# A change to a kernel

A Trainium2 kernel in raw Bass for eight cores. Each change is traced through the code before it is run; then its result is given, and at the end why.

## The inputs

From the reference program:

~~~python
kernel_name = 'mk_recurrent_d1_jaxref_1024_4f5734'
def setup_inputs(seed: int = 0):
    np.random.seed(seed)
    _w = jnp.asarray
    def _L0_attn_setup():
        import jax, jax.numpy as jnp
        import numpy as np
        B, S, D, H = (4, 4096, 1024, 16)
        DH = D // H
        key = jax.random.key(seed)
        ks = jax.random.split(key, 6)
        std = 0.02
        return {'hidden_states': jax.random.normal(ks[0], (B, S, D), jnp.float32), 'Wq': jax.random.normal(ks[1], (D, D), jnp.float32) * std, 'bq': jnp.zeros((D,), jnp.float32), 'Wqa': jax.random.normal(ks[2], (D, H), jnp.float32) * std, 'bqa': jnp.zeros((H,), jnp.float32), 'Wk': jax.random.normal(ks[3], (D, D), jnp.float32) * std, 'bk': jnp.zeros((D,), jnp.float32), 'Wka': jax.random.normal(ks[4], (D, H), jnp.float32) * std, 'bka': jnp.zeros((H,), jnp.float32), 'Wt': jax.random.normal(ks[5], (D, D), jnp.float32) * std, 'bt': jnp.zeros((D,), jnp.float32)}
    _L0_attn_in = _L0_attn_setup()
    def _L0_ffn_setup():
        import jax, jax.numpy as jnp
        import numpy as np
        import math
        BETA = 0.9
        THRESHOLD = 1.0
        NUM_STEPS = 5
        ALPHA = 2.0
        @jax.custom_vjp
        def spike_fn(u):
            return (u > 0).astype(u.dtype)
        def _spike_fwd(u):
            return (spike_fn(u), u)
        def _spike_bwd(u, g):
            s = jnp.pi / 2.0 * ALPHA * u
            return (g * (ALPHA / 2.0) / (1.0 + s * s),)
        spike_fn.defvjp(_spike_fwd, _spike_bwd)
        key = jax.random.key(seed)
        k1, k2, k3 = jax.random.split(key, 3)
        n_embd = 1024
        x = jax.random.normal(k1, (4, 2048, n_embd), dtype=jnp.float32)
        W_fc = jax.random.normal(k2, (4 * n_embd, n_embd), dtype=jnp.float32) / math.sqrt(n_embd)
        W_proj = jax.random.normal(k3, (n_embd, 4 * n_embd), dtype=jnp.float32) / math.sqrt(4 * n_embd)
        return {'x': x, 'W_fc': W_fc, 'W_proj': W_proj}
    _L0_ffn_in = _L0_ffn_setup()
    _d = {
        "L0_attn_hidden_states": _L0_attn_in["hidden_states"],
        "L0_attn_Wq": _L0_attn_in["Wq"],
        "L0_attn_bq": _L0_attn_in["bq"],
        "L0_attn_Wqa": _L0_attn_in["Wqa"],
        "L0_attn_bqa": _L0_attn_in["bqa"],
        "L0_attn_Wk": _L0_attn_in["Wk"],
        "L0_attn_bk": _L0_attn_in["bk"],
        "L0_attn_Wka": _L0_attn_in["Wka"],
        "L0_attn_bka": _L0_attn_in["bka"],
        "L0_attn_Wt": _L0_attn_in["Wt"],
        "L0_attn_bt": _L0_attn_in["bt"],
        "L0_ffn_W_fc": _L0_ffn_in["W_fc"],
        "L0_ffn_W_proj": _L0_ffn_in["W_proj"],
    }
    _x0 = _d["L0_attn_hidden_states"]
    _d["L0_attn_hidden_states"] = jax.random.normal(jax.random.fold_in(jax.random.key(seed), 1), (8, 4096, 1024), dtype=_x0.dtype)
    del _x0
    return _d
~~~

## The kernel

This version passes the check below. Parts that the changes do not touch are left out, as marked.

~~~python
import numpy as np
import ml_dtypes
from contextlib import ExitStack
import concourse.bass as bass
import concourse.mybir as mybir
from concourse.bass_utils import run_bass_kernel_spmd
F32 = mybir.dt.float32
BF16 = mybir.dt.bfloat16
AF = mybir.ActivationFunctionType
ALU = mybir.AluOpType
AX = mybir.AxisListType
S, D, H, DH, CH = 4096, 1024, 16, 64, 8
# ... lines 13 to 18 left out
NB, T0 = 16, 256
NT = 32
NJ = 32
# ... lines 22 to 25 left out
NSTG = 8
NPIECE = 64
# ... lines 28 to 42 left out
BN_AT = {prep_slot(m) + t: 2 * m + t for m in range(4, NB) for t in range(2)}
RSTD_AT = {prep_slot(m) + 1 + t: 2 * m + t for m in range(4, NB) for t in range(2)}
NORM_AT = {prep_slot(m) + 2 + t: 2 * m + t for m in range(4, NB) for t in range(2)}
TR_AT = {prep_slot(m) + 5 + cp: (m, cp) for m in range(4, NB) for cp in range(4)}
XT_STORE_AT = {prep_slot(m) + 4: m for m in range(4, NB)}
# ... lines 48 to 70 stand in the diff
    return {n: i + 1 for i, n in enumerate(names)}
def stage(t, names):
    return [f"{t}_{n}" for n in names]
PET = counts(["wqa", "rowq", "bcq"] + stage("q", ["mt", "bc", "den", "ptr"] + [f"ex{f}" for f in range(CH)])
             + ["wkb", "rowk", "bck"] + stage("k", ["mt", "bc", "den", "ptr"] + [f"ex{f}" for f in range(CH)]))
TTS = [f"tt{f}{nh}" for f in range(CH) for nh in range(2)]
DVT = counts(["wqa", "rowq", "bcq"] + stage("q", ["rm", "mx", "dg", "sub", "rd", "ptt", "pbf0", "pbf1"] + TTS + ["sum", "b"])
# ... lines 78 to 83 stand in the diff
    Wfc_d = nc.dram_tensor("Wfc", [8, 4, 128, D], F32, kind="ExternalInput")
    Wpr_d = nc.dram_tensor("Wproj", [NJ, 128, D], F32, kind="ExternalInput")
    WqkT_d = nc.dram_tensor("WqkT", [16, 128, D], F32, kind="ExternalInput")
    Wt_d = nc.dram_tensor("Wt", [4, 128, 2 * D], F32, kind="ExternalInput")
    Wa_d = nc.dram_tensor("Wa", [128, 256], F32, kind="ExternalInput")
    bcol_d = nc.dram_tensor("bcol", [128, 24], F32, kind="ExternalInput")
    ba_d = nc.dram_tensor("ba", [1, 32], F32, kind="ExternalInput")
    out_d = nc.dram_tensor("out", [S, D], F32, kind="ExternalOutput")
    xn_d = nc.dram_tensor("xn_scratch", [NB, 128, CH * T0], BF16, kind="Internal")
    xtm_d = nc.dram_tensor("xtm_scratch", [NB, 128, 2 * D], BF16, kind="Internal")
    cnt_d = nc.dram_tensor("cnt_scratch", [NT, 128, D], BF16, kind="Internal")
    I128_d = nc.inline_tensor(np.eye(128, dtype=ml_dtypes.bfloat16), "ident128")
# ... lines 96 to 99 left out
    with ExitStack() as ctx:
        e = ctx.enter_context
        AB1 = e(nc.sbuf_tensor("AB1", [128, 32768], BF16))
        AB2 = e(nc.sbuf_tensor("AB2", [128, 32768], BF16))
        HR = e(nc.sbuf_tensor("HR", [128, 16384], BF16))
        XNF = e(nc.sbuf_tensor("XNF", [128, 4096], BF16))
        XNP = e(nc.sbuf_tensor("XNP", [128, 2048], BF16))
        XT = e(nc.sbuf_tensor("XT", [128, 2048], BF16))
        XS = e(nc.sbuf_tensor("XS", [128, 1024], F32))
        X = e(nc.sbuf_tensor("X", [128, 2048], F32))
        YS = e(nc.sbuf_tensor("YS", [128, 2048], F32))
        RBH = e(nc.sbuf_tensor("RBH", [128, 1024], F32))
        CNT = e(nc.sbuf_tensor("CNT", [128, 2048], BF16))
        SC = e(nc.sbuf_tensor("SC", [128, 512], F32))
        I128 = e(nc.sbuf_tensor("I128", [128, 128], BF16))
        WAB = e(nc.sbuf_tensor("WAB", [128, 256], BF16))
        WXA = e(nc.sbuf_tensor("WXA", [128, 128], BF16))
        ONES = e(nc.sbuf_tensor("ONES", [128, 128], BF16))
        SMF = e(nc.sbuf_tensor("SMF", [128, 96], F32))
        SMB = e(nc.sbuf_tensor("SMB", [128, 104], BF16))
        PS = [e(nc.psum_tensor(f"PS{i}", [128, 512], F32)) for i in range(8)]
        sem = {n: e(nc.semaphore(n)) for n in DMA_SEMS + ENG_SEMS}
# ... lines 122 to 129 left out
        CNTF = CNT[:].bitcast(F32)
        XTF = XT[:].bitcast(F32)
        XNPF = XNP[:].bitcast(F32)
        XNF512 = XNF[:].rearrange("p (b c t) -> p c b t", b=2, c=CH)
        XB = X[:].bitcast(BF16)
        XSB = XS[:].bitcast(BF16)
        LNS, BCOL, SUM = SMF[:, 0:32], SMF[:, 32:56], SMF[:, 56:72]
        PQ, PK, MX, CEPS = SMF[:, 72:80], SMF[:, 80:88], SMF[0:16, 88:90], SMF[:, 90:91]
        RBC = SUM
        BCB, RM = SMB[:, 0:24], SMB[:, 24:40]
        DIAG, ROWA, BAB = SMB[0:16, 40:56], SMB[0:1, 56:72], SMB[0:1, 72:104]
        WA, WB = WAB[:, 0:128], WAB[:, 128:256]
        EM = XB[0:16, 0:1024]
# ... lines 143 to 147 left out
        CROW = XSB[0:1, 0:1024]
        CB = XS[:]
        FT = HR[:, 6144:8192].bitcast(F32)
        CROW2 = XNF[0:1, 0:1024]
        def ind(t, k):
            i = 5 * (t - 30) + k
            return AB1[:, i * 1024:(i + 1) * 1024]
# ... lines 155 to 161 stand in the diff
        def pr_dst(i):
            return AB2[:, i * 1024:(i + 1) * 1024]
        def h_slot(j):
            return HR[:, j * 512:(j + 1) * 512]
# ... lines 166 to 180 stand in the diff
            return xnf(m) if m < 4 else XNP[:]
        def kxn(m):
            return XSB if m % 2 == 0 else XNP[:]
        def h2_slot(g):
            return H2[:, (g % 4) * 256:(g % 4) * 256 + 256]
        def cnt_slot(t):
            return CNT[:, (t % 2) * 1024:(t % 2) * 1024 + 1024]
        def stat(gt, i, n=1):
            return LNS[:, (gt % 2) * 16 + i:(gt % 2) * 16 + i + n]
        def pkw_slot(eb):
            return XT if eb % 2 == 0 else XNP
# ... lines 192 to 194 left out
            return HR[:, 4096 + (t % 2) * 1024:4096 + (t % 2) * 1024 + 1024]
        def gate(t):
            return (XT if t % 2 == 0 else XNP)[:].bitcast(F32)
# ... lines 198 to 208 stand in the diff
                    if p == 0:
                        sp.wait_ge(sem["st_xn"], 16 * (NB - 4))
                        sp.wait_ge(sem["st_xt"], 16 * (NB - 4))
                        sp.wait_ge(sem["qsc"], NB)
                        sp.wait_ge(sem["wqc"], 16)
                        sp.wait_ge(sem["tr"], 4 * NB)
                    else:
                        sp.wait_ge(sem["ksc"], NB)
                i, c = xtm_use(p, t)
                if t >= 6:
                    sp.wait_ge(sem["pool"], n - 5)
                sp.dma_start(XTM[i], xtm_d[t // 2][:, (t % 2) * 1024:(t % 2) * 1024 + 1024]).then_inc(
# ... lines 221 to 257 stand in the diff
                    sp.wait_ge(sem["st_xn"], 16 * (b - 2))
# ... lines 259 to 264 stand in the diff
                if g in WQ_AT:
                    for i in range(*WQ_AT[g]):
                        if i >= 3:
                            sp.wait_ge(sem["wqc"], i - 2)
# ... lines 269 to 275 stand in the diff
                    sp.wait_ge(sem["wqc"], i)
                    if i == 8:
                        sp.wait_ge(sem["qsc"], 4)
                    sp.dma_start(XS[:], WqkT_d[i]).then_inc(sem["lw2"], 16)
                if g in (76, 91):
                    m = 0 if g == 76 else 1
                    if m == 0:
# ... lines 283 to 289 stand in the diff
                    sp.dma_start(EM, MASK_d.ap()).then_inc(sem["le"], 16)
                for p, s0 in ((0, SQ0), (1, SK0)):
                    if s0 + 1 <= g < s0 + 33:
                        load_xtm(p, g - s0 - 1)
                if g + 5 in KSC_AT:
# ... lines 295 to 297 left out
                    else:
                        sp.wait_ge(sem["ksc"], m - 1)
                    sp.dma_start(kxn(m), xn_d[m]).then_inc(sem[f"lk{m % 2}"], 16)
# ... lines 301 to 306 left out
                    sp.dma_start(X[:], Wt_d[eb]).then_inc(sem["lwt"], 16)
# ... lines 308 to 321 left out
        def load_final(sp, t):
# ... lines 323 to 325 left out
            if t % 2 == 0:
                if t >= 4:
                    sp.wait_ge(sem["fmm"], 2 * (t - 2))
                sp.dma_start(final_xn(t // 2), xn_d[t // 2]).then_inc(sem[f"lx{(t // 2) % 2}"], 16)
# ... lines 330 to 336 left out
            sp.dma_start(x_slot(t), x_d[t * 128:(t + 1) * 128, :]).then_inc(sem[f"xf{t % 2}"], 16)
# ... lines 338 to 340 left out
        def pool_prog(po):
            def xt_store(m):
                po.wait_ge(sem["norm"], 2 * m + 2)
                if m > 4:
                    po.wait_ge(sem["st_xt"], 16 * (m - 4))
                po.dma_start(xtm_d[m], XT[:]).then_inc(sem["st_xt"], 16)
            def xn_store(m):
                po.wait_ge(sem["trev"], 4 * m + 4)
                if m > 4:
                    po.wait_ge(sem["st_xn"], 16 * (m - 4))
                po.dma_start(xn_d[m], xn_out(m)).then_inc(sem["st_xn"], 16)
            def first_cnt_store(p):
                t = FIRST_ORDER[p]
                po.wait_ge(sem["spk"], 5 * (p + 1))
                po.dma_start(cnt_d[t], cnt_slot(t)).then_inc(sem[f"st_cnt{t % 2}"], 16)
            def cnt_store(b, t):
                po.wait_ge(sem["spk"], 10 * b + 5 * (t + 1))
                po.dma_start(cnt_d[2 * b + t], cnt_slot(t)).then_inc(sem[f"st_cnt{t}"], 16)
            def out_store(t):
                po.wait_ge(sem["fadd"], t + 1)
                po.dma_start(out_d[t * 128:(t + 1) * 128, :], x_slot(t)).then_inc(sem[f"so{t % 2}"], 16)
# ... lines 362 to 370 stand in the diff
                    for i in range(*WQ_AT[g - 3]):
                        if i == 0:
                            po.wait_ge(sem["ymm"], NJ)
                        po.wait_ge(sem[f"lw{i % 3}"], 16 * (i // 3 + 1))
                        po.tensor_copy(HR[:, i * 1024:(i + 1) * 1024], STGQ[i % 3]).then_inc(sem["wqc"], 1)
                if g - 3 in WK_AT:
                    i = WK_AT[g - 3]
                    if i == 8:
                        po.wait_ge(sem["spk"], 10)
                    po.wait_ge(sem["lw2"], 16 * (i - 5))
                    po.tensor_copy(HR[:, i * 1024:(i + 1) * 1024], XS[:]).then_inc(sem["wqc"], 1)
# ... lines 382 to 391 left out
            po.wait_ge(sem["tmul"], 2)
            po.wait_ge(sem["xf0"], 16 * (NT // 2))
            po.tensor_tensor(x_slot(30), x_slot(30), gate(30), ALU.add).then_inc(sem["tadd_p"], 1)
            po.wait_ge(sem["so0"], 16 * (NT // 2 - 1))
# ... lines 396 to 411 stand in the diff
                        ins = pe.matmul(bank[:, ci * 256 + t * 128:ci * 256 + (t + 1) * 128],
                                        xt_slot(2 * m + t)[:, c * 128:(c + 1) * 128], I128[:], start=True, stop=True)
                ins.then_inc(sem["tr"], 1)
            def fc_cols(j, c):
                w = (j // 4) * 4096 + c * 512 + (j % 4) * 128
                return AB1[:, w:w + 128]
# ... lines 418 to 447 stand in the diff
                    pe.wait_ge(sem["yev_d" if j else "yev_a"], 1)
                for c in range(CH):
                    ins = pe.matmul(PS[4 + j % 2][:, 0:256], fc_cols(j, c),
                                    xnf(b)[:, c * 256:(c + 1) * 256], start=(c == 0), stop=(c == 7))
                ins.then_inc(sem["hmm"], 1)
            def ymm(g):
                b, j = g // NJ, g % NJ
                pe.wait_ge(sem["sqr"], g - NJ + 1)
                h2 = h2_slot(g)
                for t in range(2):
                    for nh in range(2):
                        if j == 0:
                            pe.wait_ge(sem["yev_d" if nh else "yev_a"], 2 + t if b == 2 else 2 * b - 1 + t)
                        ins = pe.matmul(PS[2 * t + nh][:], h2[:, t * 128:(t + 1) * 128],
                                        AB2[:, j * 1024 + nh * 512:j * 1024 + (nh + 1) * 512],
                                        start=(j == 0), stop=(j == NJ - 1))
                ins.then_inc(sem["ymm"], 1)
            def weight_scores(wbase, acol, dc):
                for fc in range(CH):
                    w = wbase + fc * 1024 + dc * 128
                    ins = pe.matmul(PS[6][:, dc * 16:(dc + 1) * 16], HR[:, w:w + 128],
# ... lines 469 to 479 left out
            def scores(bank, xn):
                for t in range(2):
                    o = PS[bank][:, t * 16:(t + 1) * 16]
                    for c in range(CH):
                        ins = pe.matmul(o, xn[:, c * 256 + t * 128:c * 256 + t * 128 + 128],
                                        WXA[:, c * 16:(c + 1) * 16], start=(c == 0), stop=(c == 7))
                return ins
            def q_scores(m):
# ... lines 488 to 496 stand in the diff
                    pe.wait_ge(sem["qsev"], QSC_ORDER.index(m))
                scores(6, qxn(m)).then_inc(sem["qsc"], 1)
            def k_scores(m):
                pe.wait_ge(sem[f"lk{m % 2}"], 16 * (m // 2 + 1))
                pe.wait_ge(sem["dvt"], DVT["bck"])
                if m >= 2:
                    pe.wait_ge(sem["ksev"], m - 1)
                scores(6 + m % 2, kxn(m)).then_inc(sem["ksc"], 1)
            def soft_max(p):
                pe.wait_ge(sem["dvt"], DVT[p + "_rm"])
                pe.matmul(PS[6][0:16, 0:128], RM, I128[:], start=True, stop=True).then_inc(sem["pet"], 1)
            def soft_spread(p):
                pe.wait_ge(sem["dvt"], DVT[p + "_dg"])
                pe.matmul(PS[6][:, 128:144], ONES[0:16, :], DIAG, start=True, stop=True).then_inc(sem["pet"], 1)
# ... lines 511 to 517 stand in the diff
                ins.then_inc(sem["pet"], 1)
            def pool_tile(p, t):
# ... lines 520 to 523 left out
                for c in range(CH):
                    ins = pe.matmul(PS[6][:, c * 16:(c + 1) * 16], XTM[i][:, c * 128:(c + 1) * 128],
                                    ENT[:, t * 16:(t + 1) * 16], start=(t == 0 and c == 0),
                                    stop=(t == NT - 1 and c == 7))
                ins.then_inc(sem["pool"], 1)
            def pool_turn(p):
                pe.wait_ge(sem["dvt"], DVT[p + "_ptt"])
                for c in range(CH):
                    ins = pe.matmul(PS[6 + c // 4][0:16, (c % 4) * 128:(c % 4) * 128 + 128],
                                    WXA[:, c * 16:(c + 1) * 16], I128[:], start=True, stop=True)
                ins.then_inc(sem["pet"], 1)
            def expand(p, fc):
                if fc == 0:
                    pe.wait_ge(sem["dvt"], DVT[p + "_pbf1"])
                    pe.wait_ge(sem["le"], 16)
                else:
                    pe.wait_ge(sem["dvt"], DVT[f"{p}_tt{fc - 1}1"])
                for nh in range(2):
                    ins = pe.matmul(PS[6 + nh][:], EM[:, fc * 128:(fc + 1) * 128],
                                    PBF[:, nh * 512:(nh + 1) * 512], start=True, stop=True)
                ins.then_inc(sem["pet"], 1)
            def m_unit(u):
# ... lines 546 to 551 left out
                if i < 8:
# ... lines 553 to 556 left out
                    for e2 in range(2):
                        w = (2 * eb + e2) * 1024 + i * 128
                        ins = pe.matmul(o[:, e2 * 128:(e2 + 1) * 128], HR[:, w:w + 128], I128[:],
                                        start=False, stop=(e2 == 1))
                else:
# ... lines 562 to 564 left out
                    for e2 in range(2):
                        for bc in (0, 16):
                            col = bc + 2 * eb + e2
                            ins = pe.matmul(o[:, e2 * 128:(e2 + 1) * 128], BCB[:, col:col + 1], I128[:],
                                            start=False, stop=(e2 == 1 and bc == 16))
                ins.then_inc(sem["mmu"], 1)
            def final(k):
                t, nh = k // 2, k % 2
                bank = PS[6 + nh if k < 62 else 4 + nh]
# ... lines 574 to 578 left out
                    pe.wait_ge(sem["relu"], NC)
# ... lines 580 to 582 left out
                for c in range(CH):
                    ins = pe.matmul(bank[:], xn[:, c * 256 + (t % 2) * 128:c * 256 + (t % 2) * 128 + 128],
                              HR[:, 8192 + c * 1024 + nh * 512:8192 + c * 1024 + nh * 512 + 512],
                              start=(c == 0), stop=(c == 7 and k < 60))
                if k >= 60:
                    pe.wait_ge(sem["crow"], 1)
                    ins = pe.matmul(bank[:], ONES[0:1, :], CROW2[:, nh * 512:(nh + 1) * 512], start=False, stop=True)
                ins.then_inc(sem["fmm"], 1)
            def count_sum(t):
                for k in range(5):
                    pe.wait_ge(sem["ind"], 5 * (t - 30) + k + 1)
                    for nh in range(2):
                        ins = pe.matmul(PS[2 * (t - 30) + nh][:], I128[:], ind(t, k)[:, nh * 512:(nh + 1) * 512],
                                        start=(k == 0), stop=(k == 4))
                        if k == 4:
                            ins.then_inc(sem["csum"], 1)
# ... lines 599 to 603 left out
            pe.wait_ge(sem["li"], 16)
            for m in range(2):
                for cp in range(4):
                    transposes(m, cp)
            for j in range(NJ):
# ... lines 609 to 616 stand in the diff
                if g in TR_AT:
                    transposes(*TR_AT[g])
                if WQA0 <= g < WQA0 + 4:
                    if g == WQA0:
                        pe.wait_ge(sem["wqc"], 8)
                        pe.wait_ge(sem["bias"], 5)
                        pe.wait_ge(sem["yev_a"], 4)
                    weight_scores(0, 0, 2 * (g - WQA0))
                    ins = weight_scores(0, 0, 2 * (g - WQA0) + 1)
                    if g == WQA0 + 3:
                        ins.then_inc(sem["pet"], 1)
# ... lines 628 to 647 left out
                if WKB0 <= g < WKB0 + 4:
                    if g == WKB0:
                        pe.wait_ge(sem["wqc"], 16)
                        pe.wait_ge(sem["dvt"], DVT["wb"])
                    weight_scores(8192, 128, 2 * (g - WKB0))
                    ins = weight_scores(8192, 128, 2 * (g - WKB0) + 1)
# ... lines 654 to 664 left out
                if g >= G0 + LAG:
                    ymm(g - LAG)
            for g in range(NG - LAG, NG):
                ymm(g)
# ... lines 669 to 672 left out
        def act_prog(ac):
            def rstd(gt):
                ac.wait_ge(sem["bn"], 3 * gt + 3)
                ac.activation(stat(gt, 14), stat(gt, 13), AF.Ln, bias=CEPS).then_inc(sem["rstd"], 1)
                ac.wait_ge(sem["rstd"], 2 * gt + 1)
                ac.activation(stat(gt, 15), stat(gt, 14), AF.Exp, scale=-0.5).then_inc(sem["rstd"], 1)
# ... lines 679 to 699 stand in the diff
                        ac.wait_ge(sem["y0"], i + 1)
                    else:
                        ac.wait_ge(sem["ymm"], NJ)
                    ac.copy(y_slot(t)[:, 0:512], PS[2 * t][:]).then_inc(sem["yev_a"], 1)
            def y_evac(b):
                ac.wait_ge(sem["ymm"], NJ * b)
                ac.wait_ge(sem["spk"], 10 * b)
                for t in range(2):
                    ac.copy(YS[:, t * 1024:t * 1024 + 512], PS[2 * t][:]).then_inc(sem["yev_a"], 1)
# ... lines 709 to 711 left out
            def m_evac(u):
# ... lines 713 to 719 left out
                else:
                    ac.copy(CROW[:, eb * 256:(eb + 1) * 256], PS[6 + u % 2][0:1, 0:256]).then_inc(sem["mev"], 1)
            def bias_row_out():
                ac.wait_ge(sem["cbm"], 2)
                for nh in range(2):
                    ac.copy(CB[:, nh * 512:(nh + 1) * 512], PS[6 + nh][:]).then_inc(sem["cbev"], 1)
            def silu(t):
# ... lines 727 to 732 left out
                if t < 2:
                    ac.wait_ge(sem["mmu"], 36)
# ... lines 735 to 761 stand in the diff
                ac.wait_ge(sem["sqr"], g - NJ - 1)
                ac.wait_ge(sem["hmm"], g - NJ + 1)
                ac.activation(RB[:, (g % 2) * 256:(g % 2) * 256 + 256], PS[4 + j % 2][:, 0:256],
                              AF.Relu).then_inc(sem["relu"], 1)
                if b > 2 and j == LAG - 1:
                    y_evac(b - 1)
                if g in RSTD_AT:
                    rstd(RSTD_AT[g])
                if g in TR_AT:
                    tr_evac(*TR_AT[g])
# ... lines 772 to 781 left out
                if g == NG - NJ + 6:
                    ac.wait_ge(sem["hmm"], NC - NJ)
                    ac.copy(CROW2, CB[0:1, :]).then_inc(sem["crow"], 1)
            y_evac(NB - 1)
            for t in (30, 31):
                ac.wait_ge(sem["fadd"], t - 1)
                for nh in range(2):
                    ac.wait_ge(sem["csum"], 2 * (t - 30) + nh + 1)
                    ac.activation(gate(t)[:, nh * 512:(nh + 1) * 512], PS[2 * (t - 30) + nh][:], AF.Silu,
# ... lines 791 to 797 stand in the diff
                    ve.bn_stats(stat(gt, 6 * hf, 6), prep_x(gt)[:, hf * 512:(hf + 1) * 512]).then_inc(sem["bn"], 1)
                ve.wait_ge(sem["bn"], 3 * gt + 2)
                ve.bn_aggr(stat(gt, 12, 2), stat(gt, 0, 12)).then_inc(sem["bn"], 1)
# ... lines 801 to 816 stand in the diff
                        ve.wait_ge(sem["y0"], i + 1)
                    else:
                        ve.wait_ge(sem["ymm"], NJ)
                    ve.tensor_copy(y_slot(t)[:, 512:1024], PS[2 * t + 1][:]).then_inc(sem["yev_d"], 1)
            def y_evac(b):
                ve.wait_ge(sem["ymm"], NJ * b)
                ve.wait_ge(sem["spk"], 10 * b)
                for t in range(2):
                    ve.tensor_copy(YS[:, t * 1024 + 512:(t + 1) * 1024], PS[2 * t + 1][:]).then_inc(sem["yev_d"], 1)
            def first_spike(i):
                p, k = i // 5, i % 5
                t = FIRST_ORDER[p]
                yt, cs = y_slot(t), cnt_slot(t)
                if k == 0:
# ... lines 831 to 836 stand in the diff
                else:
                    ve.wait_ge(sem["spk"], i)
                    ve.scalar_tensor_tensor(cs, yt, TAUS[k], cs, ALU.is_gt, ALU.add).then_inc(sem["spk"], 1)
            def spike(b, i):
                t, k = i // 5, i % 5
                yt, cs = YS[:, t * 1024:(t + 1) * 1024], cnt_slot(t)
# ... lines 843 to 912 left out
                    ve.wait_ge(sem["lwt"], 16 * (eb + 1))
# ... lines 914 to 933 left out
            def final_add(t):
                ve.wait_ge(sem["fmul"], 2 * t + 2)
                ve.wait_ge(sem[f"xf{t % 2}"], 16 * (t // 2 + 1))
                ve.tensor_add(x_slot(t), gate(t), x_slot(t)).then_inc(sem["fadd"], 1)
            ve.memset(CEPS, EPS).then_inc(sem["bias"], 1)
            ve.memset(ONES[:], 1.0).then_inc(sem["bias"], 1)
            ln_stats(0)
            ln_stats(1)
            ln_norm(0)
            ln_norm(1)
            ln_stats(2)
# ... lines 945 to 950 stand in the diff
            ve.tensor_copy(BCB, BCOL).then_inc(sem["bias"], 1)
            for j in range(NJ):
                ve.wait_ge(sem["relu"], j + 1)
                rr = RBH[:, (j % 2) * 512:(j % 2) * 512 + 512]
                ve.tensor_mul(h_slot(j), rr, rr).then_inc(sem["sqr"], 1)
                if j in BN1_AT:
# ... lines 957 to 962 stand in the diff
                if g >= G0 + 4:
                    ve.wait_ge(sem["ymm"], g - NJ - 3)
                ve.wait_ge(sem["relu"], g - NJ + 1)
# ... lines 966 to 971 left out
                if g in BN_AT:
                    ln_stats(BN_AT[g])
                if g in NORM_AT:
                    ln_norm(NORM_AT[g])
# ... lines 976 to 985 left out
                    ve.wait_ge(sem["qsc"], QSC_ORDER.index(m) + 1)
                    if m == 2:
                        ve.wait_ge(sem["dvt"], DVT["bcq"])
                    scores_out(m, 6).then_inc(sem["qsev"], 1)
# ... lines 990 to 1012 left out
                    ve.wait_ge(sem["ksc"], m + 1)
                    if m == 0:
                        ve.wait_ge(sem["dvt"], DVT["bck"])
                    scores_out(m, 6 + m % 2).then_inc(sem["ksev"], 1)
# ... lines 1017 to 1025 left out
            ve.wait_ge(sem["hmm"], NC)
# ... lines 1027 to 1076 left out
~~~

## The check

Each version is built for the chip and then run in the instruction-level simulator with its race detector on. The run must end, and the outputs must be finite and agree with the reference within bounds. A version can fail by a data race, a semaphore race, a deadlock, NaN or inf, wrong values, a read of memory that it has not written, or a refusal by the build. The simulator fills memory that was never written with NaN and refuses most reads of bytes that still belong to an earlier tile.

## Change 1, to the kernel above

~~~diff
--- before.py
+++ after.py
@@ -48,23 +48,24 @@
 XN_STORE_AT = {prep_slot(m) + 9: m for m in range(4, NB)}
 WQ_AT = {64: (0, 3), 68: (3, 6), 72: (6, 8)}
 WK_AT = {WK0 + 3 * i: 8 + i for i in range(8)}
-BN1_AT = {2: 4, 4: 5, 12: 6, 14: 7}
-NORM1_AT = {6: 4, 7: 5, 17: 6, 18: 7}
+BN1_AT = {20: 4, 21: 5, 31: 6}
+NORM1_AT = {23: 4, 24: 5}
+TR1_AT = {26 + cp: (2, cp) for cp in range(4)}
+NSPLIT = 4
 FIRST_ORDER = (2, 3, 0, 1)
 SPIKE1_AT = {G0 + 2 + i + i // 2: i for i in range(20)}
 CNT1_AT = {G0 + 4 + (5 * p + 4) * 3 // 2: p for p in range(4)}
-TR1_AT = {9: (2, 0), 10: (2, 1), 11: (2, 2), 12: (2, 3), 20: (3, 0), 21: (3, 1), 22: (3, 2), 23: (3, 3)}
 QSC_ORDER = (2, 3, 0, 1) + tuple(range(4, NB))
 QSC_AT = {88: 2, 90: 3, 92: 0, 96: 1} | {prep_slot(m) + 11: m for m in range(4, NB)}
 KSC_AT = {KSC0 + 2 * m: m for m in range(NB)}
 M_AT = {M0 + u: u for u in range(36)}
 FINAL_AT = {final_slot(k): k for k in range(60)}
 SILU_AT = {final_slot(2 * t) - (2 if t < 28 else 3): t for t in range(30)}
-DMA_SEMS = (["li", "lc", "x0", "x1", "x2", "x3"] + [f"w{i}" for i in range(NSTG)]
-            + ["lw0", "lw1", "lw2", "lq", "le", "lk0", "lk1", "lwt", "lf0", "lf1", "st_f0", "st_f1", "st_f2", "st_f3", "st_xn", "st_xt"]
+DMA_SEMS = (["li", "lc"] + [f"x{i}" for i in range(8)] + [f"w{i}" for i in range(NSTG)] + [f"v{i}" for i in range(6)]
+            + ["lw0", "lw1", "lw2", "lq", "le", "lk0", "lk1", "lwt", "lf0", "lf1", "st_f0", "st_f1", "st_f2", "st_f3", "st_t0", "st_t1", "st_t2", "st_t3", "st_xn", "st_xt"]
             + [f"lp{i}" for i in range(6)]
             + ["st_cnt0", "st_cnt1", "xf0", "xf1", "cr0", "cr1", "lx0", "lx1", "so0", "so1", "sot"])
-ENG_SEMS = ["wcast", "bias", "bn", "rstd", "norm", "tr", "trev", "wqc", "qsc", "qsev", "ksc", "ksev", "pool",
+ENG_SEMS = ["wcast", "bias", "bn", "rstd", "norm", "tr", "trev", "trev_d", "wqc", "qsc", "qsev", "ksc", "ksev", "pool",
             "hmm", "relu", "sqr", "ymm", "y0", "yev_a", "yev_d", "spk", "pkw", "mmu", "mev", "cbm", "cbev", "pet", "dvt", "act",
             "crow", "ind", "csum", "tsilu", "tmul", "tadd_d", "tadd_p", "fmm", "fsum", "fsilu", "fmul", "fadd"]
 def counts(names):
@@ -78,6 +79,8 @@
              + ["wb", "wkb", "rowk", "bck"]
              + stage("k", ["rm", "mx", "dg", "sub", "rd", "ptt", "pbf0", "pbf1"] + TTS + ["sum", "b", "pk"]))
 ACT_T = counts(["q_exp", "k_exp"])
+def act_evacs(m):
+    return {0: 4, 1: 6, 2: 10}[m] if m < 3 else 10 + 4 * (m - 3)
 def build_nc():
     nc = bass.Bass("TRN2", target_bir_lowering=False)
     x_d = nc.dram_tensor("x", [S, D], F32, kind="ExternalInput")
@@ -155,7 +158,7 @@
         XTM = [XT[:, 0:1024], XT[:, 1024:2048], XNP[:, 0:1024], XNP[:, 1024:2048],
                XSB[:, 0:1024], XSB[:, 1024:2048]]
         STG1 = [AB2F[:, 8192 + i * 1024:8192 + (i + 1) * 1024] for i in range(8)]
-        STG2 = [YS[:, 0:1024], YS[:, 1024:2048], CNTF, XS[:], X[:, 0:1024], X[:, 1024:2048], XTF, XNPF]
+        STG2 = [YS[:, 0:1024], YS[:, 1024:2048], X[:, 0:1024], X[:, 1024:2048], XTF, XNPF]
         STGQ = [HRF[:, 6144:7168], HRF[:, 7168:8192], XS[:]]
         def fc_dst(i):
             return AB1[:, i * 1024:(i + 1) * 1024]
@@ -166,15 +169,17 @@
         def y_slot(t):
             return YS[:, t * 1024:(t + 1) * 1024] if t < 2 else HRF[:, 4096 + (t - 2) * 1024:5120 + (t - 2) * 1024]
         def prep_x(gt):
-            return YS[:, (gt - 2) * 1024:(gt - 1) * 1024] if gt in (2, 3) else x_slot(gt)
+            return YS[:, (gt % 2) * 1024:(gt % 2) * 1024 + 1024] if gt in (2, 3, 6, 7) else x_slot(gt)
         def x_slot(t):
             return X[:, (t % 2) * 1024:(t % 2) * 1024 + 1024]
+        def xt_block(m):
+            return (XT, XNP, CNT, XSB)[m] if m < 4 else XT
         def xt_slot(gt):
-            return (XNP if gt // 2 == 1 else XT)[:, (gt % 2) * 1024:(gt % 2) * 1024 + 1024]
+            return xt_block(gt // 2)[:, (gt % 2) * 1024:(gt % 2) * 1024 + 1024]
         def xnf(b):
             return XNF[:, (b % 2) * 2048:(b % 2) * 2048 + 2048]
         def xn_out(m):
-            return xnf(m) if m < 2 else XNP[:]
+            return xnf(m) if m < 4 else XNP[:]
         def qxn(m):
             if m < 2:
                 return XSB
@@ -198,11 +203,11 @@
         def sync_prog(sp):
             def load_x(gt):
                 if gt in (8, 9):
-                    sp.wait_ge(sem["wcast"], 32 + 28 + gt - 8 + 1)
+                    sp.wait_ge(sem["wcast"], 32 + 31 + gt - 8)
                 elif gt >= 4:
-                    sp.wait_ge(sem["norm"], gt - 3 if gt < 6 else gt - 1)
+                    sp.wait_ge(sem["norm"], gt - 3 if gt < 8 else gt - 1)
                 sp.dma_start(prep_x(gt), x_d[gt * 128:(gt + 1) * 128, :]).then_inc(
-                    sem[f"x{gt if gt < 4 else gt % 2}"], 16)
+                    sem[f"x{gt if gt < 8 else gt % 2}"], 16)
             def load_xtm(p, t):
                 n = 32 * p + t
                 if t == 0:
@@ -221,37 +226,28 @@
                     sem[f"lp{i}"], 16)
             for gt in range(4):
                 load_x(gt)
-                if gt == 1:
-                    sp.dma_start(I128[:], I128_d.ap()).then_inc(sem["li"], 16)
             for i in range(32):
                 if i >= 8:
                     sp.wait_ge(sem["wcast"], i - 7)
                 sp.dma_start(STG1[i % 8], Wfc_d[i // 4, i % 4]).then_inc(sem[f"w{i % 8}"], 16)
-                if i == 3:
-                    sp.dma_start(BCOL, bcol_d.ap()).then_inc(sem["lc"], 16)
-                    sp.dma_start(CNTF[:, 0:256], Wa_d.ap()).then_inc(sem["lc"], 16)
-                    sp.dma_start(CNTF[0:1, 256:288], ba_d.ap()).then_inc(sem["lc"], 16)
-                if i in (7, 8, 16, 17):
-                    load_x(i - 3 if i < 9 else i - 10)
-            for i in range(32):
+                if i == 23:
+                    load_x(4)
+                    load_x(5)
+            load_x(6)
+            load_x(7)
+            for i in range(16):
                 sp.wait_ge(sem["wcast"], 32 + i - 7)
-                if i < 2:
-                    sp.wait_ge(sem["norm"], 4)
-                elif i == 2:
-                    sp.wait_ge(sem["bias"], 5)
-                elif i in (4, 5):
+                sp.dma_start(STG1[i % 8], Wpr_d[i]).then_inc(sem[f"w{i % 8}"], 16)
+            for i in range(16):
+                if i >= 6:
+                    sp.wait_ge(sem["wcast"], 48 + i - 5)
+                elif i < 2:
                     sp.wait_ge(sem["norm"], 8)
-                elif i == 6:
-                    sp.wait_ge(sem["tr"], 16)
-                    sp.wait_ge(sem["st_f3"], 32)
-                elif i == 7:
-                    sp.wait_ge(sem["st_f3"], 32)
-                sp.dma_start(STG2[i % 8], Wpr_d[i]).then_inc(sem[f"w{i % 8}"], 16)
-                if i in (16, 17):
-                    sp.wait_ge(sem["hmm"], NJ)
-                    sp.wait_ge(sem[f"st_f{i - 16}"], 32)
-                    sp.wait_ge(sem[f"st_f{i - 14}"], 32)
-                    sp.dma_start(xnf(i - 14), xn_d[i - 14]).then_inc(sem[f"lf{i % 2}"], 16)
+                elif i < 4:
+                    sp.wait_ge(sem["norm"], 6)
+                else:
+                    sp.wait_ge(sem[f"st_t{i - 4}"], 16)
+                sp.dma_start(STG2[i % 6], Wpr_d[16 + i]).then_inc(sem[f"v{i % 6}"], 16)
             for g in range(G0 - 7, NG):
                 b, j = g // NJ, g % NJ
                 if j == 20 and 3 <= b < NB - 1:
@@ -259,6 +255,7 @@
                     sp.wait_ge(sem["hmm"], NJ * (b - 1))
                     if b < 5:
                         sp.wait_ge(sem["qsc"], b - 2)
+                        sp.wait_ge(sem[f"st_f{b - 1}"], 16)
                     sp.dma_start(xnf(b + 1), xn_d[b + 1]).then_inc(sem[f"lf{(b + 1) % 2}"], 16)
                 if g + 7 in BN_AT:
                     load_x(BN_AT[g + 7])
@@ -269,7 +266,7 @@
                         elif i < 2:
                             sp.wait_ge(sem["ymm"], NJ)
                         else:
-                            sp.wait_ge(sem["wcast"], 32 + 28)
+                            sp.wait_ge(sem["st_t3"], 16)
                         sp.dma_start(STGQ[i % 3], WqkT_d[i]).then_inc(sem[f"lw{i % 3}"], 16)
                 if g in WK_AT:
                     i = WK_AT[g]
@@ -283,7 +280,7 @@
                         sp.wait_ge(sem["wqc"], 8)
                     else:
                         sp.wait_ge(sem["qsc"], 3)
-                    sp.wait_ge(sem["st_f0" if m == 0 else "st_f1"], 32)
+                    sp.wait_ge(sem["st_f0" if m == 0 else "st_f1"], 16)
                     sp.dma_start(XSB, xn_d[m]).then_inc(sem["lq"], 16)
                 if g == SQ0 - 4:
                     sp.wait_ge(sem["norm"], NT)
@@ -362,9 +359,12 @@
             for i in range(32):
                 po.wait_ge(sem[f"w{i % 8}"], 16 * (i // 8 + 1))
                 po.tensor_copy(fc_dst(i), STG1[i % 8]).then_inc(sem["wcast"], 1)
-            for i in range(32):
+            for i in range(16):
                 po.wait_ge(sem[f"w{i % 8}"], 16 * (4 + i // 8 + 1))
-                po.tensor_copy(pr_dst(i), STG2[i % 8]).then_inc(sem["wcast"], 1)
+                po.tensor_copy(pr_dst(i), STG1[i % 8]).then_inc(sem["wcast"], 1)
+            for i in range(16):
+                po.wait_ge(sem[f"v{i % 6}"], 16 * (i // 6 + 1))
+                po.tensor_copy(pr_dst(16 + i), STG2[i % 6]).then_inc(sem["wcast"], 1)
             for g in range(G0, NG):
                 b, j = g // NJ, g % NJ
                 if g - 3 in WQ_AT:
@@ -396,16 +396,17 @@
             po.wait_ge(sem["so1"], 16 * (NT // 2 - 1))
         def pe_prog(pe):
             def transposes(m, cp):
-                n = 4 * m + cp
-                bank = PS[6 + cp % 2 if m < 4 else 7]
+                bank = PS[((0, 1, 2, 3), (6, 7, 0, 1), (0, 1, 2, 3), (6, 7, 4, 5))[m][cp] if m < 4 else 7]
                 if cp == 0:
                     pe.wait_ge(sem["norm"], 2 * m + 2)
-                if n == 16:
+                if m == 1 and cp >= 2:
+                    pe.wait_ge(sem["trev"], cp - 1)
+                if m == 3 and cp == 2:
+                    pe.wait_ge(sem["relu"], NJ)
+                if m == 4 and cp == 0:
                     pe.wait_ge(sem["yev_d"], 4)
-                if m < 4 and n >= 2:
-                    pe.wait_ge(sem["trev"], n - 1)
-                if m >= 4:
-                    pe.wait_ge(sem["trev"], n)
+                elif m >= 4:
+                    pe.wait_ge(sem["trev"], act_evacs(m - 1) + cp)
                 for ci in range(2):
                     c = 2 * cp + ci
                     for t in range(2):
@@ -418,30 +419,38 @@
             def first_hmm(j):
                 pe.wait_ge(sem["wcast"], 4 * (j // 4) + 4)
                 if j == 0:
-                    pe.wait_ge(sem["trev"], 8)
+                    pe.wait_ge(sem["trev"], act_evacs(1))
+                    pe.wait_ge(sem["trev_d"], 2)
                 if j >= 2:
                     pe.wait_ge(sem["relu"], j - 1)
                 for c in range(CH):
                     ins = pe.matmul(PS[4 + j % 2][:], fc_cols(j, c), XNF512[:, c], start=(c == 0), stop=(c == 7))
                 ins.then_inc(sem["hmm"], 1)
-            def first_ymm(j):
+            def first_ymm(j, tiles):
                 pe.wait_ge(sem["wcast"], 32 + j + 1)
                 pe.wait_ge(sem["sqr"], j + 1)
-                if j == 0:
-                    pe.wait_ge(sem["relu"], NJ)
-                    pe.wait_ge(sem["trev"], 16)
-                for t in (2, 0, 1, 3):
+                for t in tiles:
+                    if j == 0 and t < 2:
+                        pe.wait_ge(sem["trev"], act_evacs(1) + 2 * t + 2)
+                    if j == 0 and t == 2:
+                        pe.wait_ge(sem["trev_d"], 6)
                     for nh in range(2):
                         ins = pe.matmul(PS[2 * t + nh][:], h_slot(j)[:, t * 128:(t + 1) * 128],
                                         AB2[:, j * 1024 + nh * 512:j * 1024 + (nh + 1) * 512],
                                         start=(j == 0), stop=(j == NJ - 1))
                     if j == NJ - 1 and t != 3:
                         ins.then_inc(sem["y0"], 1)
-                ins.then_inc(sem["ymm"], 1)
+                if 3 in tiles:
+                    ins.then_inc(sem["ymm"], 1)
             def hmm(b, j):
                 g = b * NJ + j
                 if j == 0:
-                    pe.wait_ge(sem[f"lf{b % 2}"], 16 * (b // 2))
+                    if b == 2:
+                        pe.wait_ge(sem["trev"], act_evacs(2))
+                    elif b == 3:
+                        pe.wait_ge(sem["trev_d"], 6)
+                    else:
+                        pe.wait_ge(sem[f"lf{b % 2}"], 16 * (b // 2 - 1))
                 if g >= G0 + 2:
                     pe.wait_ge(sem["relu"], g - NJ - 1)
                 else:
@@ -488,9 +497,12 @@
                 if m < 2:
                     pe.wait_ge(sem["lq"], 16 * (m + 1))
                 elif m < 4:
-                    pe.wait_ge(sem[f"lf{m % 2}"], 16)
-                else:
-                    pe.wait_ge(sem["trev"], 4 * m + 4)
+                    if m == 2:
+                        pe.wait_ge(sem["trev"], act_evacs(2))
+                    else:
+                        pe.wait_ge(sem["trev_d"], 6)
+                else:
+                    pe.wait_ge(sem["trev"], act_evacs(m))
                 if m == 2:
                     pe.wait_ge(sem["dvt"], DVT["bcq"])
                 else:
@@ -511,7 +523,7 @@
             def soft_den(p):
                 pe.wait_ge(sem["act"], ACT_T[p + "_exp"])
                 if p == "q":
-                    pe.wait_ge(sem["trev"], 4 * NB)
+                    pe.wait_ge(sem["trev"], act_evacs(NB - 1))
                 for t in range(NT):
                     ins = pe.matmul(PS[7][0:16, 0:1], ENT[:, t * 16:(t + 1) * 16], ONES[:, 0:1],
                                     start=(t == 0), stop=(t == NT - 1))
@@ -609,8 +621,14 @@
                 first_hmm(j)
                 if j in TR1_AT:
                     transposes(*TR1_AT[j])
-            for j in range(NJ):
-                first_ymm(j)
+            for j in range(NSPLIT):
+                first_ymm(j, (0, 1))
+            for cp in range(4):
+                transposes(3, cp)
+            for j in range(NSPLIT):
+                first_ymm(j, (2, 3))
+            for j in range(NSPLIT, NJ):
+                first_ymm(j, (2, 0, 1, 3))
             for g in range(G0, NG):
                 b, j = g // NJ, g % NJ
                 hmm(b, j)
@@ -679,21 +697,24 @@
             def tr_evac(m, cp):
                 ac.wait_ge(sem["tr"], 4 * m + cp + 1)
                 if m == 2 and cp == 0:
-                    ac.wait_ge(sem["st_f1"], 32)
-                if 3 <= m <= 4 and cp == 0:
-                    ac.wait_ge(sem[f"st_f{m - 1}"], 32)
+                    ac.wait_ge(sem["hmm"], NJ)
+                    ac.wait_ge(sem["st_f0"], 16)
+                if m == 4 and cp == 0:
+                    ac.wait_ge(sem["wcast"], NPIECE)
                 if m > 4 and cp == 0:
                     ac.wait_ge(sem["st_xn"], 16 * (m - 4))
                     ac.wait_ge(sem["qsc"], m)
-                if m == 4 and cp == 0:
-                    ac.wait_ge(sem["wcast"], NPIECE)
-                ac.copy(xn_out(m)[:, cp * 512:(cp + 1) * 512],
-                        PS[6 + cp % 2 if m < 4 else 7][:]).then_inc(sem["trev"], 1)
-            def first_store(m):
+                bank = PS[((0, 1, 2, 3), (6, 7, 0, 1), (0, 1, 2, 3))[m][cp] if m < 4 else 7]
+                ac.copy(xn_out(m)[:, cp * 512:(cp + 1) * 512], bank[:]).then_inc(sem["trev"], 1)
+            def first_xn_store(m):
+                if m != 3:
+                    ac.wait_ge(sem["trev"], act_evacs(m))
+                if m % 2 == 1:
+                    ac.wait_ge(sem["trev_d"], 2 if m == 1 else 6)
+                ac.dma_start(xn_d[m], xn_out(m)).then_inc(sem[f"st_f{m}"], 16)
+            def first_xt_store(m):
                 ac.wait_ge(sem["norm"], 2 * m + 2)
-                ac.wait_ge(sem["trev"], 4 * m + 4)
-                ac.dma_start(xtm_d[m], (XNP if m == 1 else XT)[:]).then_inc(sem[f"st_f{m}"], 16)
-                ac.dma_start(xn_d[m], xn_out(m)).then_inc(sem[f"st_f{m}"], 16)
+                ac.dma_start(xtm_d[m], xt_block(m)[:, 0:2048]).then_inc(sem[f"st_t{m}"], 16)
             def first_y_evac():
                 for i, t in enumerate((2, 0, 1, 3)):
                     if t != 3:
@@ -735,27 +756,42 @@
                 else:
                     ac.wait_ge(sem["fadd"], t - 1)
                 ac.activation(gate(t), src, AF.Silu, scale=0.2).then_inc(sem["fsilu"], 1)
+            ac.dma_start(I128[:], I128_d.ap()).then_inc(sem["li"], 16)
             ac.wait_ge(sem["bias"], 1)
-            for gt in range(4):
-                rstd(gt)
-            for m in range(2):
-                for cp in range(4):
-                    tr_evac(m, cp)
-            first_store(0)
+            rstd(0)
+            ac.dma_start(BCOL, bcol_d.ap()).then_inc(sem["lc"], 16)
+            ac.dma_start(CNTF[:, 0:256], Wa_d.ap()).then_inc(sem["lc"], 16)
+            ac.dma_start(CNTF[0:1, 256:288], ba_d.ap()).then_inc(sem["lc"], 16)
+            rstd(1)
+            tr_evac(0, 0)
+            tr_evac(0, 1)
+            rstd(2)
+            tr_evac(0, 2)
+            rstd(3)
+            tr_evac(0, 3)
+            tr_evac(1, 0)
+            tr_evac(1, 2)
             for j in range(NJ):
                 if j >= 2:
                     ac.wait_ge(sem["sqr"], j - 1)
                 ac.wait_ge(sem["hmm"], j + 1)
                 ac.activation(RBH[:, (j % 2) * 512:(j % 2) * 512 + 512], PS[4 + j % 2][:],
                               AF.Relu).then_inc(sem["relu"], 1)
-                if j == 2:
-                    first_store(1)
                 if j - 1 in BN1_AT:
                     rstd(BN1_AT[j - 1])
-                if j in TR1_AT:
-                    tr_evac(*TR1_AT[j])
-                if j in (13, 24):
-                    first_store(2 if j == 13 else 3)
+                if j in (27, 28):
+                    first_xn_store(j - 27)
+            rstd(6)
+            tr_evac(2, 0)
+            tr_evac(2, 1)
+            rstd(7)
+            tr_evac(2, 2)
+            tr_evac(2, 3)
+            for m, j in ((0, 6), (1, 8), (2, 24), (3, 26)):
+                ac.wait_ge(sem["ymm"], j)
+                first_xt_store(m)
+            first_xn_store(2)
+            first_xn_store(3)
             first_y_evac()
             for g in range(G0, NG):
                 b, j = g // NJ, g % NJ
@@ -791,7 +827,7 @@
                                   scale=0.2).then_inc(sem["tsilu"], 1)
         def dve_prog(ve):
             def ln_stats(gt):
-                ve.wait_ge(sem[f"x{gt if gt < 4 else gt % 2}"], 16 if gt < 4 else 16 * (gt // 2))
+                ve.wait_ge(sem[f"x{gt if gt < 8 else gt % 2}"], 16 if gt < 8 else 16 * (gt // 2 - 2))
                 if gt >= 2:
                     ve.wait_ge(sem["norm"], gt - 1)
                 for hf in range(2):
@@ -801,16 +837,22 @@
             def ln_norm(gt):
                 m, t = gt // 2, gt % 2
                 ve.wait_ge(sem["rstd"], 2 * gt + 2)
-                if m >= 2 and t == 0:
-                    ve.wait_ge(sem["tr"], 4 if m == 2 else 4 * m)
-                    if m <= 4:
-                        ve.wait_ge(sem[f"st_f{0 if m == 2 else m - 1}"], 32)
-                    else:
-                        ve.wait_ge(sem["st_xt"], 16 * (m - 4))
-                    if m == 4:
-                        ve.wait_ge(sem["wcast"], NPIECE - 1)
+                if m == 2 and t == 0:
+                    ve.wait_ge(sem["bias"], 5)
+                if m == 4 and t == 0:
+                    ve.wait_ge(sem["wcast"], NPIECE)
+                if m > 4 and t == 0:
+                    ve.wait_ge(sem["tr"], 4 * m)
+                    ve.wait_ge(sem["st_xt"], 16 * (m - 4))
                 ve.tensor_scalar(xt_slot(gt), prep_x(gt), stat(gt, 12), stat(gt, 15),
                                  ALU.subtract, ALU.mult).then_inc(sem["norm"], 1)
+            def tr_evac(m, cp):
+                ve.wait_ge(sem["tr"], 4 * m + cp + 1)
+                if m == 3 and cp == 0:
+                    ve.wait_ge(sem["hmm"], NJ)
+                    ve.wait_ge(sem["st_f1"], 16)
+                ve.tensor_copy(xn_out(m)[:, cp * 512:(cp + 1) * 512],
+                               PS[((6, 7, 0, 1) if m == 1 else (6, 7, 4, 5))[cp]][:]).then_inc(sem["trev_d"], 1)
             def first_y_evac():
                 for i, t in enumerate((2, 0, 1, 3)):
                     if t != 3:
@@ -831,6 +873,8 @@
                     if p == 0:
                         ve.wait_ge(sem["yev_a"], 4)
                         ve.wait_ge(sem["yev_d"], 4)
+                        ve.wait_ge(sem["st_t2"], 16)
+                        ve.wait_ge(sem["tr"], 12)
                     if p >= 2:
                         ve.wait_ge(sem[f"st_cnt{t % 2}"], 16)
                     ve.tensor_scalar(cs, yt, TAUS[0], None, ALU.is_gt).then_inc(sem["spk"], 1)
@@ -945,6 +989,8 @@
             ln_stats(3)
             ln_norm(2)
             ln_norm(3)
+            tr_evac(1, 1)
+            tr_evac(1, 3)
             ve.wait_ge(sem["lc"], 48)
             ve.tensor_copy(WAB[:], CNTF[:, 0:256]).then_inc(sem["bias"], 1)
             ve.tensor_copy(BAB, CNTF[0:1, 256:288]).then_inc(sem["bias"], 1)
@@ -957,6 +1003,11 @@
                     ln_stats(BN1_AT[j])
                 if j in NORM1_AT:
                     ln_norm(NORM1_AT[j])
+            ln_stats(7)
+            ln_norm(6)
+            ln_norm(7)
+            for cp in range(4):
+                tr_evac(3, cp)
             first_y_evac()
             for g in range(G0, NG):
                 b, j = g // NJ, g % NJ
~~~

### Trace

1. Hunks in order.
 - Schedules: BN1_AT, NORM1_AT and TR1_AT move later; new NSPLIT=4. Semaphores x4..x7, v0..v5, st_t0..3 and trev_d are added, with `act_evacs(m)`.
 - STG2 shrinks to six slots (YS×2, X×2, XTF, XNPF). `prep_x` puts tiles 6 and 7 in YS. `xt_block` gives XT, XNP, CNT, XSB for m<4. `xn_out` uses XNF for m<4.
 - SP: load_x changes; I128/BCOL/Wa/ba leave this queue; Wproj 0..15 go through STG1, 16..31 through STG2; lf loads of blocks 2 and 3 go; st_f thresholds become 16.
 - Pool: two cast loops.
 - PE: transposes banks and waits, first_ymm split, hmm and q_scores waits, soft_den.
 - ACT: tr_evac, split stores, new prologue and tail.
 - DVE: ln_stats, ln_norm, new tr_evac, spike waits, tail.

2. Input loads. Tiles 4 and 5 go to X once `norm` reaches 1 and 2, which free tiles 0 and 1. Tiles 6 and 7 go to YS at `norm` 3 and 4, which free tiles 2 and 3. Each of x0..x7 gets one 16 before gt=8. `ln_stats(8)` waits 16*(8//2-2)=32 on x0: gt 0 and 8 make 32. For gt=9 on x1 the same sum holds. For gt=10, 16*3=48 on x0: the third use. Consistent.

3. Transposes 0 and 1. m=0 takes banks 0-3, m=1 takes 6,7,0,1. m=1 cp 2 waits `trev` 1 (bank 0 copied) and cp 3 waits 2 (bank 1). ACT copies (0,0..3),(1,0),(1,2), giving trev=6; DVE copies (1,1),(1,3), giving trev_d=2. `first_hmm(0)` waits both. Closed.

4. Transposes 2 and 3. m=2 fills banks 0-3 at j=26..29, evacuated by ACT as trev 7..10 after `hmm` 32 and st_f0. first_ymm tiles 0 and 1 wait 6+2t+2 = 8 and 10, covering banks 0,1 and 2,3. m=3 uses 6,7,4,5 and waits `relu` 32 before bank 4; DVE evacuates it, trev_d=6, and tile 2 waits 6. Sound.

5. Prologue progress: can SP stall on itself? v0 waits `norm` 8, which needs loads issued earlier, such as first-layer weights and x6/x7. v4 waits st_t0, behind ymm≥6, which needs wcast 38, and 48 casts come from STG1. st_t1 needs ymm 8, wcast 40. st_t2 and st_t3 need ymm 24 and 26, wcast 56 and 58, reached with v loads that wait on neither. No cycle.

6. Pool casts: pr_dst(16..21) overwrite STG1[0..2], which casts 8..10 of the first loop read (wcast 41..43), while SP had waited only 40 before v0. These are a read then a write of the same partitions on Pool, in program order; the Trainium skill says each Q7 core begins instruction N+1 only after its share of N. That is ordered within a core, so it closes on the chip. How the detector counts it is not shown.

7. CNT and XS reuse. Wa/ba staging in CNTF is read before bias 5, and `ln_norm(4)` waits 5. Spike counts wait st_t2 and tr 12. STGQ[2]=XS waits st_t3, issued after ymm 26, which follows the m=3 transposes on PE, whose matmuls complete in order. Closed.

8. `trev` is now incremented only by ACT, with totals: m=0→4, m=1→6, m=2→10, m=3→10, m=4→14, m=5→18, m=6→22. Before the change it was 4m+4 for every m. Does every waiter follow? transposes uses `act_evacs(m-1) + cp`; q_scores and soft_den use act_evacs. The Pool's store remains, untouched by any hunk:
 `po.wait_ge(sem["trev"], 4 * m + 4)` in `xn_store(m)`.
 For m=4 it asks for 20, while block 4's four copies bring the semaphore to 14.

9. Can later blocks lift it to 20? That needs block 5 whole (18) and two copies of block 6. ACT's `tr_evac(5, 0)` does `ac.wait_ge(sem["st_xn"], 16 * (m - 4))`, i.e. st_xn≥16. The only increment of st_xn printed is in `xn_store`, whose first instance is m=4, itself waiting on trev 20. trev_d does not count toward trev, and no other printed instruction increments trev. So ACT holds at trev=14 and Pool holds at 20: a two-engine cycle. ACT then issues no further relu, so PE and DVE stall behind it too.

10. Could the Pool call be skipped? `XN_STORE_AT = {prep_slot(m) + 9: m for m in range(4, NB)}` schedules m=4 onward, and the load of xn_d[b+1] waits `sem["st_xn"], 16 * (b - 2)`, so these stores are expected to happen. The loop lines calling it are left out, but without the call st_xn would stay at 0 and ACT would stop all the same.

11. Forecast. The early pipeline's banks, stages and thresholds close; the Pool overwrite in step 6 is a lesser doubt. The stale `4 * m + 4` against a trev that is now six lower is met on every schedule at block 5, and halts the run. A deadlock is expected.

Verdict before the run: it deadlocks (chance of passing: 3 in 100).

### Result

The version failed with a data race.

~~~text
RaceCondition: Single-core race (core 0)
WRITE(AB2) without proper synchronization with prior op READ(AB2) which is Pool instruction #45, but this WRITE is only synchronized with Pool instructions through #44.
Prior Instruction I-15495 :  PL TensorCopy out=[dt.bfloat16@AB2_set+8192:[[32768, 128], [1, 1024]]] in=[dt.float32@AB2_set+8192:[[16384, 128], [1, 1024]]]  update:S[wcast]++1
Current Instruction I-15511 :  PL TensorCopy out=[dt.bfloat16@AB2_set+16384:[[32768, 128], [1, 1024]]] in=[dt.float32@YS_set:[[2048, 128], [1, 1024]]]  update:S[wcast]++1
~~~

## Trying a fix

Step 6 names this pair: #45 is the cast from `STG1[0]` (offset 8192, `wcast` 41), while the write to `pr_dst(16)` at 16384 is ordered only through #44, `wcast` 40. Pool must wait for 48 between the loops. Steps 8 and 9's `xn_store` needs `act_evacs(m)`.

~~~diff
--- before.py
+++ after.py
@@ -343,5 +343,5 @@
                 po.dma_start(xtm_d[m], XT[:]).then_inc(sem["st_xt"], 16)
             def xn_store(m):
-                po.wait_ge(sem["trev"], 4 * m + 4)
+                po.wait_ge(sem["trev"], act_evacs(m))
                 if m > 4:
                     po.wait_ge(sem["st_xn"], 16 * (m - 4))
@@ -363,4 +363,5 @@
                 po.wait_ge(sem[f"w{i % 8}"], 16 * (4 + i // 8 + 1))
                 po.tensor_copy(pr_dst(i), STG1[i % 8]).then_inc(sem["wcast"], 1)
+            po.wait_ge(sem["wcast"], 48)
             for i in range(16):
                 po.wait_ge(sem[f"v{i % 6}"], 16 * (i // 6 + 1))
~~~

The 48 first casts need no later Pool work, so the new wait ends, and it orders every read of `STG1` before `pr_dst(16)` through `pr_dst(31)`. For block 4 `xn_store` now asks for 14, which its four copies supply, and block 5 for 18. No cycle is added. The remaining risk is a fault in the moved stores and staging buffers, or a stale count in a left-out line. Chance of passing: 83 in 100.

The patched version passed the check.

The run confirms that the two edits together end without a race or a stall, and the outputs agree; the patched version was not run on a chip. No run tested either hunk alone. The reported pair is now ordered by a wait, and the threshold in `xn_store` follows the copies that raise `trev`. "Pool must wait for 48" is too strong: `pr_dst(16)` needs 41, and from `STG2` cast 6 on the loads already waited at least 49.

## Why change 1 failed

The rule that decides comes from the message: program order on Pool does not count as synchronization, so the overwriting cast needs a wait (on Pool ahead of it, or one carried by its load) or an explicit drain that covers the read. In the starting kernel the load feeding `pr_dst(16)` waited 32+16-7 = 41, above the 32 casts that read STG1.

The second rule concerns the store: a threshold has to follow what its semaphore is given. With some copies moved to `trev_d`, `4 * m + 4` asks for more than `trev` holds after block `m`'s copies, and block 5's copies wait for the store of block 4.

On a chip this pair appears harmless. Both operands cover 128 partitions from start 0, and the Trainium skill's GPSIMD page says a core starts the next instruction after finishing its share of the last. So the page and the message differ, and the wait satisfies the checker.

The trace in hindsight. Step 6 had the pair and the numbers, then closed the matter "on the chip" and left the detector as "not shown". Step 11 called it "a lesser doubt". Its statement that the early pipeline's stages and thresholds close was therefore false, and its forecast named a failure that the run did not reach. The check includes the race detector, so a chip argument could not close it. The change itself makes casts 33 to 48 read `STG1` and drops the transitive wait: the new v0 to v5 loads inherit 40. Time also decided the ranking: this write comes before Pool's `for g in range(G0, NG)` loop, well before block 5.

Steps 8 and 9 hold on recount. Their deadlock was never seen in a run, since the race came first, and the patched version mends its threshold in the same try.

To carry over. When staging moves so that Pool casts overwrite the buffer earlier Pool casts read, check that a wait covers those reads, either one on Pool ahead of the overwriting cast or one carried by the load that feeds it, or that an explicit drain on Pool stands between, because the race detector did not accept Pool program order here. Rank such a pair by when it is met, ahead of a later stall.
